# A change to a kernel

A Trainium2 kernel in raw Bass. Each change is traced through the code before it is run; then its result is given, and at the end why.

## The inputs

From the reference program:

~~~python
kernel_name = 'mk_conv_preact_d4_conv_nhwc64_r2_b68665'
~~~

The reference program's inputs, by name, type and shape:

~~~text
x: float32 [1, 256, 256, 32]
L0_conv_src_mask: int32 [1, 256]
L0_conv_norm_scale: float32 [32]
L0_conv_norm_bias: float32 [32]
L0_conv_Wl: float32 [32, 64]
L0_conv_bl: float32 [64]
L0_conv_Wr: float32 [32, 64]
L0_conv_br: float32 [64]
L0_conv_Wlg: float32 [32, 64]
L0_conv_blg: float32 [64]
L0_conv_Wrg: float32 [32, 64]
L0_conv_brg: float32 [64]
L0_conv_Wog: float32 [32, 64]
L0_conv_bog: float32 [64]
L0_conv_out_norm_scale: float32 [64]
L0_conv_out_norm_bias: float32 [64]
L0_conv_Wo: float32 [64, 32]
L0_conv_bo: float32 [32]
L1_conv_src_mask: int32 [1, 256]
L1_conv_norm_scale: float32 [32]
L1_conv_norm_bias: float32 [32]
L1_conv_Wl: float32 [32, 64]
L1_conv_bl: float32 [64]
L1_conv_Wr: float32 [32, 64]
L1_conv_br: float32 [64]
L1_conv_Wlg: float32 [32, 64]
L1_conv_blg: float32 [64]
L1_conv_Wrg: float32 [32, 64]
L1_conv_brg: float32 [64]
L1_conv_Wog: float32 [32, 64]
L1_conv_bog: float32 [64]
L1_conv_out_norm_scale: float32 [64]
L1_conv_out_norm_bias: float32 [64]
L1_conv_Wo: float32 [64, 32]
L1_conv_bo: float32 [32]
L2_conv_src_mask: int32 [1, 256]
L2_conv_norm_scale: float32 [32]
L2_conv_norm_bias: float32 [32]
L2_conv_Wl: float32 [32, 64]
L2_conv_bl: float32 [64]
L2_conv_Wr: float32 [32, 64]
L2_conv_br: float32 [64]
L2_conv_Wlg: float32 [32, 64]
L2_conv_blg: float32 [64]
L2_conv_Wrg: float32 [32, 64]
L2_conv_brg: float32 [64]
L2_conv_Wog: float32 [32, 64]
L2_conv_bog: float32 [64]
L2_conv_out_norm_scale: float32 [64]
L2_conv_out_norm_bias: float32 [64]
L2_conv_Wo: float32 [64, 32]
L2_conv_bo: float32 [32]
L3_conv_W_in: float32 [32, 128]
L3_conv_conv_w: float32 [64, 4]
L3_conv_conv_b: float32 [64]
L3_conv_W_x: float32 [64, 34]
L3_conv_W_dt: float32 [2, 64]
L3_conv_b_dt: float32 [64]
L3_conv_A_log: float32 [64, 16]
L3_conv_D_skip: float32 [64]
L3_conv_W_out: float32 [64, 32]
~~~

## The kernel

This version passes the check below. Parts that the changes do not touch are left out, as marked.

~~~python
from contextlib import ExitStack
import concourse.bass as bass
from concourse import mybir
P = 128
F32 = mybir.dt.float32
BF16 = mybir.dt.bfloat16
I32 = mybir.dt.int32
ALU = mybir.AluOpType
ACT = mybir.ActivationFunctionType
def mamba_layer(nc, shared, dt_dram, out):
    T, N = out.shape[2], out.shape[1]
    DM = 32
    D = 64
    TAPS = 4
    G = 4
    NG = N // G
    SUB = 2
    CHUNKS = NG // SUB
    HALF = SUB * T
    W = 2 * HALF
    DG = 8
    S = 2 * DG
    DA_RING = H_RING = 4
    DTB_RING = 4
    LAG = 3
    with ExitStack() as ctx:
        def sb(name, shape, dt=F32):
            return ctx.enter_context(nc.sbuf_tensor("m_" + name, shape, dt))
        def ps(name, shape, dt=F32):
            return ctx.enter_context(nc.psum_tensor("m_" + name, shape, dt))
        def sem(name):
# ... lines 32 to 38 stand in the diff
        gn_bias = sb("gn_bias", [P, 1])
        (avg, w_in, conv_w, w_z, wx_dt, w_dt, w_bc, w_out, w_skip, vecs, a_log, spread, gather) = (t for t, _ in shared.weights)
        w_conv = sb("w_conv", [P, TAPS // 2, P])
        w_dt2 = sb("w_dt2", [P, P])
# ... lines 43 to 52 stand in the diff
        cs = [sb(f"cs{q}", [P, W]) for q in range(2)]
        dtb = [sb(f"dtb{i}", [P, W]) for i in range(DTB_RING)]
        da = sb("da", [P, DA_RING, 2 * SUB, T])
        hs = sb("hs", [P, H_RING, W])
        gated = sb("gated", [P, W])
        fin = sb("fin", [P, HALF])
        pb = [ps(f"pb{i}", [P, W]) for i in range(2)]
        misc = [ps(f"misc{i}", [P, HALF]) for i in range(2)]
        py = [ps(f"py{q}", [P, HALF]) for q in range(2)]
        zeroed, stat_done, avg_done, gn_log, gn_ready = (
# ... lines 63 to 66 left out
        with nc.Block() as block:
            @block.scalar
            def _(a):
                a.wait_ge(w_ready, ALL_W)
                nc.scalar.activation(a_neg[:, :], a_log[:, :], ACT.Exp).then_inc(a_exp, 1)
                a.wait_ge(avg_done, 2)
                a.wait_ge(zeroed, 1)
                nc.scalar.activation(gn_scale[:, :], misc[0][:, 1:2], ACT.Ln, bias=eps[:, 0:1]).then_inc(gn_log, 1)
                a.wait_ge(gn_log, 1)
                nc.scalar.activation(gn_scale[:, :], gn_scale[:, :], ACT.Exp, scale=-0.5).then_inc(gn_ready, 1)
                a.wait_ge(wdt_ready, 1)
                nc.scalar.copy(w_dt2[:, :], misc[1][:, 0:P]).then_inc(wdt_copied, 1)
            @block.tensor
            def _(pe):
                pe.wait_ge(w_ready, ALL_W)
                nc.tensor.matmul(misc[1][:, 0:P], wx_dt[:, :], w_dt[:, :], start=True, stop=True).then_inc(wdt_ready, 1)
                pe.wait_ge(stat_done, 1)
                nc.tensor.matmul(misc[0][:, 0:1], avg[:, :], mean_var[:, 0:1], start=True, stop=True).then_inc(avg_done, 1)
                pe.wait_ge(stat_done, 2)
# ... lines 86 to 92 stand in the diff
                nc.vector.memset(da[:, :, :, 0:1], 0.0)
                v.wait_ge(w_ready, ALL_W)
                for t in range(TAPS // 2):
                    nc.vector.tensor_tensor(w_conv[:, t, :], w_in[:, :], conv_w[:, t, :], ALU.mult)
                v.wait_ge(a_exp, 1)
                nc.vector.tensor_scalar(a_neg[:, :], a_neg[:, :], -1.0, None, ALU.mult).then_inc(a_ready, 1)
                nc.vector.bn_aggr(mean_var[:, :], shared.stats[:, :, :]).then_inc(stat_done, 1)
                v.wait_ge(avg_done, 1)
                v.wait_ge(stat_done, 1)
                nc.vector.tensor_tensor(group_dev[:, 0:1], misc[0][:, 0:1], mean_var[:, 0:1], ALU.subtract).then_inc(a_ready, 1)
                v.wait_ge(a_ready, 2)
                nc.vector.scalar_tensor_tensor(group_dev[:, 1:2], group_dev[:, 0:1], group_dev[:, 0:1],
                                               mean_var[:, 1:2], ALU.mult, ALU.add).then_inc(stat_done, 1)
# ... lines 106 to 115 stand in the diff
        misc_used = [sem(f"misc_used{i}") for i in range(2)]
        dt_stored = [sem(f"dt_stored{i}") for i in range(2)]
        dtb_loaded = [sem(f"dtb_loaded{i}") for i in range(DTB_RING)]
# ... lines 119 to 155 stand in the diff
                for kind, op in table[name].get(s, []):
                    if kind not in kinds:
                        continue
                    if kind == NEXT2:
                        pre(k + 2, par, op)
                    elif kind == PRE:
                        pre(k + 1, 1 - par, op)
                    elif kind == OWN:
                        pre(k, par, op)
                    else:
                        post(k - 1, 1 - par, op)
            def chunk(k, par, kinds, first=False, last=False):
                for s in range(S):
                    steps(k, par, s, first, last)
                    share(k, par, kinds, s)
            for k, kinds in ((-2, (NEXT2,)), (-1, (PRE,)), (-1, (NEXT2,))):
                for s in range(S):
                    share(k, k % 2, kinds, s)
            chunk(0, 0, (NEXT2, PRE, OWN), first=True)
            with eng.Fori(1, CHUNKS - 4, 2) as k:
                chunk(k, 1, (NEXT2, PRE, OWN, POST))
                chunk(k + 1, 0, (NEXT2, PRE, OWN, POST))
            chunk(CHUNKS - 3, 1, (NEXT2, PRE, OWN, POST))
            chunk(CHUNKS - 2, 0, (PRE, OWN, POST))
            chunk(CHUNKS - 1, 1, (OWN, POST), last=True)
            if name == "tensor":
                steps(CHUNKS, 0, "drain", False, False)
            for s in range(S):
                share(CHUNKS, 0, (POST,), s)
        def half(q):
            return slice(q * HALF, (q + 1) * HALF)
        with nc.Block() as block:
            @block.tensor
            def _(pe):
                def pre(k, par, op):
                    if op == "x":
                        for q in range(2):
                            pe.wait_ge(xg_ready, 2 * k + q + 1)
                            if early(k, 1):
                                pe.wait_ge(xg_first, q + 1)
                            if not early(k, 1):
                                pe.wait_ge(misc_used[q], use(k, "x"))
                            for t in range(TAPS // 2):
                                m = nc.tensor.matmul(misc[q][:, :], w_conv[:, t, :], xg[par][:, q, :, t:t + T],
                                                     start=(t == 0), stop=(t == TAPS // 2 - 1))
                            m.then_inc(misc_ready[q], 1)
                    elif op == "z":
                        for q in range(2):
                            pe.wait_ge(misc_used[q], use(k, "z"))
                            nc.tensor.matmul(misc[q][:, :], w_z[:, :], xg[par][0:P // 2, q, :, TAPS - 1:TAPS - 1 + T],
                                             start=True, stop=True).then_inc(misc_ready[q], 1)
                    elif op == "dt":
                        for q in range(2):
                            pe.wait_ge(misc_used[q], use(k, "dt"))
                            nc.tensor.matmul(misc[q][:, :], w_dt2[:, :], act[par][:, half(q)],
                                             start=True, stop=True).then_inc(misc_ready[q], 1)
                    else:
                        b, q = "bc".index(op[0]), int(op[2])
                        for n in range(2):
                            pe.wait_ge(misc_used[n], use(k, op))
                        for n in range(2):
                            rows = slice(D * n, D * n + D)
                            nc.tensor.matmul(misc[n][:, :], w_bc[rows, b, :], act[par][rows, half(q)],
                                             start=True, stop=True).then_inc(misc_ready[n], 1)
                def sum_states(k, par, s):
                    g = S * k + s
                    q, dg = divmod(s, DG)
                    if dg == 0:
                        if not early(k, 1):
# ... lines 225 to 228 left out
                        nc.tensor.matmul(py[q][:, :], w_skip[:, :], act[par][:, half(q)], start=True, stop=False,
                                         skip_group_check=True)
                    pe.wait_ge(hc_ready, g + 1)
                    for n in range(2):
                        m = nc.tensor.matmul(py[q][D * n:D * n + D, :], gather[:, dg, :], hs[:, s % H_RING, half(n)],
                                             start=False, stop=(dg == DG - 1), skip_group_check=True)
                    m.then_inc(hc_used, 1)
                def steps(k, par, s, first, last):
                    if s == "drain":
                        for late in range(S - LAG, S):
                            sum_states(k - 1, 1 - par, late)
                        return
                    g = S * k + s
                    q, dg = divmod(s, DG)
                    if dg == 0:
                        pe.wait_ge(dtx_ready, 2 * k + q + 1)
                    if not (first and s < 2):
                        pe.wait_ge(h_ready, g - 1)
                    for n in range(2):
                        rows = slice(D * n, D * n + D)
                        m = nc.tensor.matmul(pb[s % 2][:, half(n)], spread[rows, dg, :], dtx[par][rows, half(q)],
                                             start=True, stop=True)
                    m.then_inc(b_ready, 1)
                    if s >= LAG:
                        sum_states(k, par, s - LAG)
                    elif not first:
                        sum_states(k - 1, 1 - par, S - LAG + s)
                def post(k, par, op):
                    pe.wait_ge(y_gated, 2 * k + 2)
                    for q in range(2):
                        m = nc.tensor.matmul(py[1][D * q:D * q + D, :], w_out[:, :], gated[:, half(q)],
                                             start=True, stop=True, skip_group_check=True)
                    m.then_inc(o_ready, 1)
                schedule(pe, "tensor", pre, steps, post)
            @block.scalar
            def _(a):
                a.preload_act_table_set("silu_and_others")
                a.wait_ge(shared.x_in, shared.X_LOADS)
                a.wait_ge(shared.x_in_pool, shared.X_LOADS_POOL)
                def take(k, par, q):
                    a.wait_ge(hc_used, S * k + DG * (q + 1))
                    if q == 0 and not early(k, 1):
                        a.wait_ge(o_ready, k)
                    nc.scalar.copy(gated[:, half(q)], py[q][:, :]).then_inc(y_taken, 1)
                def pre(k, par, op):
                    if op == "take0":
                        take(k, par, 0)
                    elif op in ("xg0", "xg1"):
                        q = int(op[2])
                        rows = slice(2 * DM * q, 2 * DM * q + 2 * DM)
                        if not early(k, 2):
                            a.wait_ge(misc_ready[q], use(k - 2, "z") + 1)
                        for shift in (0,) if early(k, 1) else (0, 2):
                            first = TAPS - 1 - shift
                            m = nc.scalar.activation(
                                xg[par][P // 4 * shift:P // 4 * shift + P // 2, q, :, first:first + T],
# ... lines 285 to 293 stand in the diff
                        for q in range(2):
# ... lines 295 to 303 stand in the diff
                            a.wait_ge(misc_ready[q], use(k, "z") + 1)
# ... lines 305 to 348 stand in the diff
                        if not early(k, 1):
                            a.wait_ge(busy, S * k if q else S * k - DG)
                        for n in range(2):
                            a.wait_ge(misc_ready[n], use(k, op) + 1)
                            nc.scalar.copy(dst[q][:, half(n)], misc[n][:, :]).then_inc(misc_used[n], 1)
                def decay(k, par, s, first):
                    g = S * k + s
                    a.wait_ge(dtb_loaded[s % DTB_RING], 16 * (S // DTB_RING * k + s // DTB_RING + 1))
                    if not (first and s < DA_RING):
                        a.wait_ge(h_ready, g - DA_RING + 1)
                    dg = s % DG
                    nc.scalar.activation(da[:, s % DA_RING, :, 1:T],
                                         dtb[s % DTB_RING][:, :].rearrange("p (r t) -> p r t", t=T)[:, :, 1:T],
                                         ACT.Exp, scale=a_neg[:, dg:dg + 1]).then_inc(da_ready, 1)
                def steps(k, par, s, first, last):
                    if first and s == 0:
                        decay(k, par, 0, True)
                    if s + 1 < S:
                        decay(k, par, s + 1, first)
                    elif not last:
                        decay(k + 1, 1 - par, 0, False)
                def post(k, par, op):
                    if op == "take1":
                        return take(k, par, 1)
                    a.wait_ge(fin_done, k + 1)
                    for g in range(G):
                        a.dma_start(out[:, bass.ds(SUB * k + g * NG, SUB), :],
                                    fin[DM * g:DM * g + DM, :].rearrange("p (n t) -> p n t", n=SUB)).then_inc(stored, 16)
                schedule(a, "scalar", pre, steps, post)
            @block.vector
            def _(v):
                def first_xg(q):
                    if q == 0:
                        v.wait_ge(shared.x_in, shared.X_LOADS)
                        v.wait_ge(shared.x_in_pool, shared.X_LOADS_POOL)
                        v.wait_ge(gn_ready, 2)
# ... lines 385 to 421 stand in the diff
                    if dg == 0:
                        v.wait_ge(misc_used[0], use(k, f"bq{q}") + 1)
                        v.wait_ge(misc_used[1], use(k, f"bq{q}") + 1)
                    v.wait_ge(b_ready, g + 1)
                    nc.vector.tensor_tensor(pb[s % 2][:, :], pb[s % 2][:, :], bs[q][:, :], ALU.mult).then_inc(u_done, 1)
                    v.wait_ge(u_done, g + 1)
                    v.wait_ge(da_ready, g + 1)
                    if not (first and s < H_RING):
                        v.wait_ge(hc_used, g - H_RING + 1)
                    nc.vector.tensor_tensor_scan(hs[:, s % H_RING, :], da[:, s % DA_RING, :, :].rearrange("p r t -> p (r t)"),
                                                 pb[s % 2][:, :], 0.0, ALU.mult, ALU.add).then_inc(h_ready, 1)
                def post(k, par, op):
                    v.wait_ge(o_ready, k + 1)
                    if not early(k, 1):
                        v.wait_ge(stored, 16 * G * k)
                    nc.vector.tensor_tensor(fin[:, :].rearrange("p (n t) -> p n t", n=SUB),
                                            py[1][:, :].rearrange("p (n t) -> p n t", n=SUB),
                                            xm[:, :, bass.ds(SUB * k, SUB)].rearrange("p t n -> p n t"),
                                            ALU.add).then_inc(fin_done, 1)
                schedule(v, "vector", pre, steps, post)
            @block.gpsimd
            def _(g_):
                def steps(k, par, s, first, last):
                    g = S * k + s
                    q, dg = divmod(s, DG)
                    if dg == 0:
                        g_.wait_ge(misc_used[0], use(k, f"cq{q}") + 1)
                        g_.wait_ge(misc_used[1], use(k, f"cq{q}") + 1)
                    g_.wait_ge(h_ready, g + 1)
                    nc.gpsimd.tensor_tensor(hs[:, s % H_RING, :], hs[:, s % H_RING, :], cs[q][:, :],
                                            ALU.mult).then_inc(hc_ready, 1)
                def gate(k, par, q):
                    g_.wait_ge(y_taken, 2 * k + q + 1)
                    g_.wait_ge(misc_used[q], use(k, "z") + 1)
                    nc.gpsimd.tensor_tensor(gated[:, half(q)], gated[:, half(q)], act[par][:, W + q * HALF:W + (q + 1) * HALF],
                                            ALU.mult).then_inc(y_gated, 1)
# ... lines 458 to 479 stand in the diff
                def steps(k, par, s, first, last):
                    g = S * k + s
                    q, dg = divmod(s, DG)
                    if s == 0:
                        sp.wait_ge(dt_stored[par], stores_of(k, par))
                    elif not (first and s < DTB_RING):
                        sp.wait_ge(da_ready, g - DTB_RING + 1)
                    rows = dt_dram[par, q, DG * dg:DG * dg + DG, :, :].rearrange("d n c -> d (n c)")
                    sp.dma_start(dtb[s % DTB_RING][:, :],
                                 bass.AP(rows.tensor, rows.offset, [[0, P // DG], [W, DG], [1, W]])
                                 ).then_inc(dtb_loaded[s % DTB_RING], 16)
                schedule(sp, "sync", None, steps, None)
                sp.wait_ge(stored, 16 * G * CHUNKS)
ROWS = COLS = 256
C = 32
HID = 64
BAND = 4
TAPS_B = 2 * BAND + 1
UNIT = 512
HALFROWS = 32
UNITS = 16
LAYERS = 3
TRI_W = ("w_r", "w_rg", "w_l", "w_lg", "w_og")
DIAG = HALFROWS * TAPS_B
# ... lines 504 to 507 left out
def triangle_layers(nc, w, scratch, x3, shared):
    left_dram, corner_dram, r_dram, v_dram = scratch
    LEFT = 2 * TAPS_B * HID
    T_RING, G_RING, SQ_RING, W_RING = 6, 4, 4, 3
    with ExitStack() as ctx:
        def sb(name, shape, dt=F32):
            return ctx.enter_context(nc.sbuf_tensor("t_" + name, shape, dt))
# ... lines 515 to 522 left out
        gate = sb("gate", [P, G_RING, UNIT])
# ... lines 524 to 539 left out
        bias, mean_var, group_dev, eps = (small[:, a:b] for a, b in ((0, 5), (5, 7), (7, 9), (9, 11)))
# ... lines 541 to 559 left out
        def tile_rows(t, row):
            return bass.AP(t.tensor, t.offset + row * HID * COLS, [[COLS, P], [2 * HID * COLS, 2], [1, COLS]])
        def pair(t, p):
            return t[2 * C * p:2 * C * p + 2 * C]
        def gate_slot(i):
            if i < G_RING:
                return gate[:, i, :]
# ... lines 567 to 572 left out
        in_block1 = {n: (b, i) for b, blk in enumerate(BLOCKS1) for i, n in enumerate(blk)}
        in_block3 = {n: (b, i) for b, blk in enumerate(BLOCKS3) for i, n in enumerate(blk)}
        TILES = 68
        KINDS = ("c1", "weights", "lt", "bc1", "bc3", "a1", "left", "a3", "gate1", "val1", "v1", "v3", "y1", "y2", "root1", "root3", "band")
        def plan():
            steps = [{k: [] for k in KINDS} for _ in range(90)]
            for n in A3:
                for kind, lag in (("a1", 0), ("gate1", 12), ("val1", 13)):
                    steps[n + lag][kind].append(n)
                steps[max(n // 2 * 2 - 1, 0)]["c1"].append(n)
                steps[n // 2 * 2 + 10]["bc1"].append(n)
                steps[n // 4 * 4 + 4]["v1"].append(n)
                steps[A3_STEP[n]]["a3"].append(n)
                steps[A3_STEP[n // 2 * 2 + 1] + 1]["v3"].append(n)
                steps[A3_STEP[n] + 1]["y1"].append(n)
                steps[A3_STEP[n + 1] + 1 if n + 1 in A3 else A3_STEP[n] + 2]["y2"].append(n)
# ... lines 589 to 731 left out
        use, at, release = numbering()
# ... lines 733 to 754 left out
        def tile_free(eng, key):
# ... lines 756 to 759 left out
            if kind == "r":
                eng.wait_ge(tile_stored[at[before]], use[l, "stored", n, p])
            else:
                eng.wait_ge(full[2], use[l, "y1", n])
        X_GROUP = lambda n: 0 if n < 16 else 1 if n < 24 else 2 if n < 28 else 3
        def hand_over(eng, lo, hi, groups=range(COLS // HID), arrived=shared.x_in):
# ... lines 766 to 768 left out
        with nc.Block() as block:
            @block.sync
            def _(sp):
                for part in range(4):
                    o = 16 * COLS * part
                    sp.dma_start(xc[:, BAND + o:BAND + o + 16 * COLS], w["x_cm"][:, o:o + 16 * COLS]).then_inc(x_loaded[part], 16)
                def store_right(l, n):
                    for p in range(2):
                        sp.wait_ge(free[2 + p], use[l, "val", n, p])
# ... lines 778 to 780 left out
                def out_stored(l, q):
                    for slot in range(W_RING):
                        sp.wait_ge(win_stored[slot], use[l, "outs", q][slot])
                def load_out(l, n):
# ... lines 785 to 790 left out
                    for p in range(2):
# ... lines 792 to 796 left out
                        sp.dma_start(tile[:, slot, :].rearrange("q (r k) -> q r k", r=2), src).then_inc(tile_loaded[slot], 16)
                def store_window(l, q):
                    slot = at[l, "chunk", q]
                    t = 2 * q + 1
                    for tt in (t - 1, t):
                        sp.wait_ge(free[band_bank(tt)], use[l, "band", tt])
# ... lines 803 to 812 left out
                def store_x(n):
                    sp.wait_ge(x_done, 2 * UNITS * (LAYERS - 1) + n + 1)
# ... lines 815 to 818 left out
                for l in range(LAYERS):
                    if l > 0:
                        sp.wait_ge(full[3], use[l - 1, "y2", 2 * UNITS - 1])
                        sp.wait_ge(free[3], use[l - 1, "y2", 2 * UNITS - 1])
                    for dst, name in layer_loads:
                        sp.dma_start(dst[tuple(slice(None) for _ in dst.shape)], w[f"l{l}_{name}"]).then_inc(w_loaded, 16)
                    for s, st in enumerate(STEPS):
# ... lines 826 to 832 left out
                        if l == LAYERS - 1:
                            if s == 61:
                                t = TILES - 1
                                sp.wait_ge(full[band_bank(t)], use[l, "band", t])
                                for dst, name in shared.weights:
                                    sp.dma_start(dst[tuple(slice(None) for _ in dst.shape)], w[name]).then_inc(shared.w_in, 16)
# ... lines 839 to 841 left out
                sp.wait_ge(x_stored[3], 16 * 4 * 4)
                hand_over(sp, first_row(28, 0), first_row(16, 1))
            @block.tensor
            def _(pe):
# ... lines 846 to 858 left out
                def bias_columns(l):
                    pe.wait_ge(w_loaded, ALL_W * (l + 1))
                    wait_bank(3, (l, "bias"))
# ... lines 862 to 919 left out
                def project(l, kind, n, mat, first, flip=0):
                    for p in range(2):
                        wait_bank(first + p, (l, kind, n, p))
                    for g in range(4):
# ... lines 924 to 928 left out
                        if g % 2 == 1:
                            m.then_inc(full[first + p], 1)
# ... lines 931 to 937 left out
                def spread_rstd(l, n):
                    rows, i = rstd_rows(l, "root1", n)
# ... lines 940 to 955 left out
                for l in range(LAYERS):
                    prepare(l)
                    for s, st in enumerate(STEPS):
# ... lines 959 to 1021 left out
                        for n in st["bc3"]:
                            rows, i = rstd_rows(l, "root3", n)
# ... lines 1024 to 1029 left out
            def _(a):
# ... lines 1031 to 1038 left out
                def norm_root(l):
# ... lines 1040 to 1043 left out
                    nc.scalar.activation(gn_scale[:, :], bank[1][:, 0:1], ACT.Ln, bias=eps[:, 0:1]).then_inc(free[1], 1)
                    a.wait_ge(free[1], use[l, "dev"])
                    nc.scalar.activation(gn_scale[:, :], gn_scale[:, :], ACT.Exp, scale=-0.5).then_inc(gn_rs, 1)
# ... lines 1047 to 1051 left out
                def root(l, kind, b, rows):
# ... lines 1053 to 1058 left out
                    nc.scalar.activation(rstd[0:rows, k % 2, :], bank[6][0:rows, :], ACT.Ln, bias=eps[0:rows, 1:2]).then_inc(log_done, 1)
                    a.wait_ge(log_done, k)
                    nc.scalar.activation(rstd[0:rows, k % 2, :], rstd[0:rows, k % 2, :], ACT.Exp, scale=-0.5).then_inc(rstd_done, 1)
                def left_side(l, part):
                    for w_ in range(2) if part == 0 else ():
                        a.wait_ge(full[2 + w_], use[l, "ldiag", w_])
                        nc.scalar.activation(xd[:, w_, :], bank[2 + w_][:, 0:DIAG], ACT.Identity, bias=norm_b[:, 0:1])
                        nc.scalar.activation(sd[:, w_, :], bank[2 + w_][:, 0:DIAG], ACT.Square, bias=norm_b[:, 0:1]).then_inc(free[2 + w_], 1)
                    for w_ in range(2) if part == 1 else ():
                        tables(LOGS)
                        a.wait_ge(full[4 + w_], use[l, "lvar", w_])
                        nc.scalar.activation(sd[:, w_, :], bank[4 + w_][:, 0:DIAG], ACT.Ln, bias=eps[:, 1:2]).then_inc(free[4 + w_], 1)
                        a.wait_ge(free[4 + w_], use[l, "lvar", w_])
                        nc.scalar.activation(sd[:, w_, :], sd[:, w_, :], ACT.Exp, scale=-0.5).then_inc(lroot_done, 1)
                    if part in (2, 3):
                        tables(SIGS)
                        a.wait_ge(bias_done, l + 1)
                        for p in range(2):
# ... lines 1077 to 1079 left out
                            nc.scalar.activation(sl[:, p, :], bank[4 + p][:, 0:DIAG], ACT.Sigmoid, bias=bias[:, 2:3]).then_inc(free[4 + p], 1)
# ... lines 1081 to 1092 left out
                def open_gates(l, n):
                    for p in range(2):
# ... lines 1095 to 1097 left out
                        nc.scalar.activation(gate_slot(at[key]), bank[4 + p][:, :], ACT.Sigmoid, bias=bias[:, 4:5]).then_inc(free[4 + p], 1)
                for l in range(LAYERS):
                    norm_root(l)
                    a.wait_ge(free[2], use[l, "shift"])
                    for st in STEPS:
# ... lines 1103 to 1106 left out
                        for n in st["a1"]:
# ... lines 1108 to 1110 left out
                            nc.scalar.activation(xn_unit(n), bank[n % 2][:, :], ACT.Identity, bias=norm_b[:, 0:1]).then_inc(free[n % 2], 1)
# ... lines 1112 to 1131 left out
                        for n in st["gate1"]:
                            tables(SIGS)
                            for p in range(2):
                                key = (l, "sig", n, p)
                                a.wait_ge(full[4 + p], use[l, "gate", n, p])
                                gate_free(key)
                                nc.scalar.activation(gate[:, at[key], :], bank[4 + p][:, :], ACT.Sigmoid, bias=bias[:, 3:4]).then_inc(free[4 + p], 1)
# ... lines 1139 to 1146 left out
            def _(v):
# ... lines 1148 to 1156 left out
                def prepare(l):
# ... lines 1158 to 1162 left out
                    nc.vector.tensor_tensor(group_dev[:, 0:1], bank[0][:, 0:1], mean_var[:, 0:1], ALU.subtract).then_inc(free[0], 1)
                    v.wait_ge(free[0], use[l, "mean"])
                    nc.vector.scalar_tensor_tensor(group_dev[:, 1:2], group_dev[:, 0:1], group_dev[:, 0:1],
                                                   mean_var[:, 1:2], ALU.mult, ALU.add).then_inc(stat_done, 1)
                    v.wait_ge(consts, 16 * len(const_loads))
                    v.wait_ge(gn_rs, l + 1)
                    nc.vector.tensor_scalar(norm_w[:, :], center32[:, :], gn_scale[:, 0:1], None, ALU.mult).then_inc(gn_out, 1)
                    v.wait_ge(full[2], use[l, "shift"])
                    nc.vector.tensor_scalar(norm_b[:, :], bank[2][:, 0:1], -1.0, None, ALU.mult).then_inc(free[2], 1)
                def scale_weights(l):
                    v.wait_ge(w_loaded, ALL_W * (l + 1))
                    v.wait_ge(full[3], use[l, "bias"])
                    nc.vector.tensor_tensor(bias[:, :], bank[3][:, 0:5], vec64[:, 0:5], ALU.add).then_inc(free[3], 1)
                    v.wait_ge(free[3], use[l, "bias"])
# ... lines 1177 to 1180 left out
                    nc.vector.tensor_scalar(w_ob[:, :], w_o[:, :], vec64[:, 6:7], None, ALU.mult).then_inc(mask_done, 1)
                    v.wait_ge(mask_done, l + 1)
                    nc.vector.tensor_scalar(w_o[:, :], w_o[:, :], vec64[:, 5:6], None, ALU.mult).then_inc(w_scaled, 1)
                def left_side(l, part):
                    for w_ in range(2) if part == 1 else ():
                        v.wait_ge(lroot_done, 2 * l + w_ + 1)
                        nc.vector.tensor_tensor(xd[:, w_, :], xd[:, w_, :], sd[:, w_, :], ALU.mult).then_inc(lnorm_done, 1)
# ... lines 1188 to 1203 left out
                    for again in range(2):
                        nc.vector.tensor_tensor(l4, l4, mask_rows[:, :, BAND:BAND + 1].to_broadcast(
                            [P, P, TAPS_B]), ALU.mult).then_inc(l_masked, 1)
                        v.wait_ge(l_masked, 3 * l + 1 + again)
                    nc.vector.tensor_tensor(l4, l4, mask_rows, ALU.mult).then_inc(l_masked, 1)
                def normalize(l, n):
                    b = bc1_bank(n)
                    v.wait_ge(full[b], use[l, "bc1", n])
                    nc.vector.tensor_tensor(xn_unit(n), xn_unit(n), bank[b][:, :], ALU.mult).then_inc(free[b], 1)
                def band(l, t):
# ... lines 1214 to 1218 left out
                    nc.vector.tensor_tensor(vwin[:, slot, UNIT * j:UNIT * j + UNIT].rearrange("p (h k) -> p h k", k=COLS),
                                            bank[b][:, :].rearrange("p (h k) -> p h k", k=COLS),
                                            mask_k[:, :].unsqueeze(1).to_broadcast([P, 2, COLS]), ALU.mult).then_inc(free[b], 1)
# ... lines 1222 to 1366 left out
def _layout(f):
# ... lines 1368 to 1390 left out
    for g in range(4):
        p, half = divmod(g, 2)
# ... lines 1393 to 1400 left out
    for layer in range(3):
# ... lines 1402 to 1412 left out
        rows = np.stack([np.concatenate([rows_of(p, half)[w_].reshape(8, 2, 2)[:, odd].reshape(-1)
                                         for w_ in range(2) for odd in range(2) for p in range(2)]) for half in range(2)])
        rows = padded[rows[:, :, None] + np.arange(TAPS_B)]
# ... lines 1416 to 1451 left out
        self.xm = self.big[:, :].rearrange("p (t n) -> p t n", t=ROWS)
# ... lines 1453 to 1483 left out
    dt_dram = nc.dram_tensor("dt_rows", (2, 2, 64, 2, 512), F32, kind="Internal").ap()
# ... lines 1485 to 1487 left out
~~~

## The check

Each version is built for the chip and then run in the instruction-level simulator with its race detector on. The run must end, and the outputs must be finite and agree with the reference within bounds. A version can fail by a data race, a semaphore race, a deadlock, NaN or inf, wrong values, a read of memory that it has not written, or a refusal by the build. The simulator fills memory that was never written with NaN and refuses most reads of bytes that still belong to an earlier tile. The race detector takes semaphore waits and drains, with what follows from them, as order. Queue order serves between TensorE's matmuls and transposes, except in the row-tile case below; on another engine it does not order a compute instruction's write after an earlier compute instruction's read, whatever the distance. It also counts as data races, when nothing orders them, two engines on one PSUM bank and 32-partition quadrant, reads included; two matmuls from different row tiles of one tiling mode into one bank and quadrant; and two Pool instructions in which different Q7 cores both read or both write the same 16 partitions, the cores being counted from each operand's start partition. A wait on an engine's compute instruction covers its earlier compute instructions. Most reads of SBUF or PSUM bytes last written under another tensor's name are refused, padding included.

## Change 1, to the kernel above

~~~diff
--- before.py
+++ after.py
@@ -32,7 +32,6 @@
             return ctx.enter_context(nc.semaphore("m_" + name))
         xm = shared.xm
         eps = sb("eps", [P, 1])
-        minus_one = sb("minus_one", [P, 1])
         mean_var = sb("mean_var", [P, 2])
         group_dev = sb("group_dev", [P, 2])
         gn_scale = sb("gn_scale", [P, 1])
@@ -43,10 +42,7 @@
         conv_b, b_dt = (vecs[:, i:i + 1] for i in range(2))
         a_neg = sb("a_neg", [P, DG])
         xg = [sb(f"xg{i}", [P, 2, SUB, TAPS - 1 + T]) for i in range(2)]
-        sp_u = sb("sp_u", [P, W])
         act = [sb(f"act{i}", [P, 2 * W]) for i in range(2)]
-        sp_x = sb("sp_x", [P, W])
-        sp_v = sb("sp_v", [P, W])
         dt = sb("dt", [P, W])
         dtx = [sb(f"dtx{i}", [P, W]) for i in range(2)]
         bs = [sb(f"bs{q}", [P, W]) for q in range(2)]
@@ -86,7 +82,6 @@
                 nc.tensor.matmul(misc[0][:, 1:2], avg[:, :], group_dev[:, 1:2], start=True, stop=True).then_inc(avg_done, 1)
             @block.vector
             def _(v):
-                nc.vector.memset(minus_one[:, :], -1.0)
                 nc.vector.memset(eps[:, :], 1e-5).then_inc(zeroed, 1)
                 for i in range(2):
                     nc.vector.memset(xg[i][:, :, :, 0:TAPS - 1], 0.0)
@@ -106,10 +101,10 @@
                 v.wait_ge(gn_ready, 1)
                 nc.vector.scalar_tensor_tensor(gn_bias[:, :], misc[0][:, 0:1], -1.0, gn_scale[:, :],
                                                ALU.mult, ALU.mult).then_inc(gn_ready, 1)
-        names = ("xg_ready", "xg_first", "sp_abs", "sp_exp", "sp_relu", "sp_ln", "sp_sum", "sp_act_done", "sp_loss", "sp_log", "dt_ready", "dtx_ready",
+        names = ("xg_ready", "xg_first", "dtx_ready",
                  "b_ready", "da_ready", "u_done", "h_ready", "hc_ready", "hc_used",
                  "y_taken", "y_gated", "o_ready", "fin_done", "stored")
-        (xg_ready, xg_first, sp_abs, sp_exp, sp_relu, sp_ln, sp_sum, sp_act_done, sp_loss, sp_log, dt_ready, dtx_ready,
+        (xg_ready, xg_first, dtx_ready,
          b_ready, da_ready, u_done, h_ready, hc_ready, hc_used,
          y_taken, y_gated, o_ready, fin_done, stored) = map(sem, names)
         misc_ready = [sem(f"misc_ready{i}") for i in range(2)]
@@ -119,37 +114,29 @@
         NEXT2, PRE, OWN, POST = "next2", "pre", "own", "post"
         def early(k, n):
             return isinstance(k, int) and k < n
-        FIRST_USE = {"x": 0, "dt": 1, "z": 2, "bq0": 3, "cq0": 4}
-        USE = {"x": 0, "bq1": 1, "cq1": 2, "dt": 3, "z": 4, "bq0": 5, "cq0": 6}
+        FIRST_USE = {op: i for i, op in enumerate(("x", "z", "dt", "bq0", "cq0"))}
+        USE = {op: i for i, op in enumerate(("bq1", "cq1", "x", "z", "dt", "bq0", "cq0"))}
+        OWN_USE = ("bq1", "cq1")
         def use(k, name):
             if early(k, 1) and name in FIRST_USE:
                 return FIRST_USE[name]
-            body = k if name in ("bq1", "cq1") else k - 1
+            body = k if name in OWN_USE else k - 1
             if isinstance(k, int) and body == CHUNKS - 1:
-                return len(FIRST_USE) + len(USE) * body + ("bq1", "cq1").index(name)
+                return len(FIRST_USE) + len(USE) * body + OWN_USE.index(name)
             return len(FIRST_USE) + len(USE) * body + USE[name]
         def stores_of(k, par):
             return 16 * k + (16 if par else 32)
         SHARES = {
-            "tensor": {0: [(PRE, "x")], 2: [(OWN, "bq1")], 4: [(OWN, "cq1")], 5: [(PRE, "dt")],
-                       8: [(PRE, "z"), (POST, "out")], 9: [(PRE, "bq0")], 11: [(PRE, "cq0")]},
-            "scalar": {1: [(PRE, "silu_x")], 3: [(OWN, "bq1")], 4: [(POST, "take1")], 5: [(OWN, "cq1")],
-                       6: [(PRE, "dt0"), (PRE, "dt1"), (PRE, "sp_abs")], 7: [(PRE, "sp_exp"), (PRE, "sp_ln"), (PRE, "sp_sum")],
-                       8: [(PRE, "sp_back"), (PRE, "sp_relu")], 9: [(PRE, "silu_z")], 10: [(PRE, "bq0")], 12: [(PRE, "cq0"), (OWN, "take0")],
-                       13: [(NEXT2, "xg0")], 14: [(POST, "store"), (PRE, "dt_rows")], 15: [(NEXT2, "xg1")]},
+            "tensor": {1: [(OWN, "bq1")], 3: [(OWN, "cq1")], 5: [(PRE, "x"), (PRE, "z")], 7: [(PRE, "dt")],
+                       8: [(POST, "out")], 9: [(PRE, "bq0")], 11: [(PRE, "cq0")]},
+            "scalar": {2: [(OWN, "bq1")], 4: [(POST, "take1"), (OWN, "cq1")], 6: [(PRE, "silu")], 8: [(PRE, "dt")], 9: [(PRE, "dt_rows")],
+                       10: [(PRE, "bq0")], 12: [(PRE, "cq0"), (OWN, "take0")], 13: [(NEXT2, "xg0")], 14: [(POST, "store")], 15: [(NEXT2, "xg1")]},
             "vector": {9: [(POST, "out")]},
-            "gpsimd": {5: [(POST, "gate1")], 13: [(OWN, "gate0")], 7: [(PRE, "loss0"), (PRE, "log0")], 8: [(PRE, "dt0"), (PRE, "loss1")],
-                       9: [(PRE, "log1"), (PRE, "dt1")], 10: [(PRE, "dtx0")], 11: [(PRE, "dtx1")]},
+            "gpsimd": {5: [(POST, "gate1")], 9: [(PRE, "dtx0")], 10: [(PRE, "dtx1")], 13: [(OWN, "gate0")]},
             "sync": {},
         }
         FIRST_X = {"vector": {13: [(NEXT2, "xg0")], 15: [(NEXT2, "xg1")]}}
-        FIRST = {
-            "scalar": {1: [(PRE, "silu_x")], 6: [(PRE, "dt0"), (PRE, "dt1"), (PRE, "sp_abs")], 7: [(PRE, "sp_exp"), (PRE, "sp_ln")],
-                       8: [(PRE, "dt_rows")], 9: [(PRE, "silu_z")], 10: [(PRE, "bq0")], 12: [(PRE, "cq0")]},
-            "vector": {7: [(PRE, "sp_sum"), (PRE, "sp_back"), (PRE, "sp_relu"), (PRE, "loss0"), (PRE, "loss1")],
-                       8: [(PRE, "log0"), (PRE, "log1"), (PRE, "dt0"), (PRE, "dt1"), (PRE, "dtx0"), (PRE, "dtx1")]},
-            "gpsimd": {},
-        }
+        FIRST = {"vector": {9: [(PRE, "dtx0"), (PRE, "dtx1")]}, "gpsimd": {}}
         def schedule(eng, name, pre, steps, post):
             def share(k, par, kinds, s):
                 table = FIRST if kinds == (PRE,) and k == -1 and name in FIRST else FIRST_X if isinstance(k, int) and k == -2 and name in FIRST_X else SHARES
@@ -285,9 +272,8 @@
                                 xm[rows, :, bass.ds(SUB * k, SUB)].rearrange("p t n -> p n t"),
                                 ACT.Identity, bias=gn_bias[rows, 0:1], scale=gn_scale[rows, 0:1])
                         m.then_inc(xg_ready, 1)
-                    elif op == "silu_x":
-                        if not early(k, 1):
-                            a.preload_act_table_set("silu_and_others")
+                    elif op == "silu":
+                        a.preload_act_table_set("silu_and_others")
                         if not early(k, 2):
                             a.wait_ge(hc_used, S * (k - 1) - DG + 1)
                             a.wait_ge(dtx_ready, 2 * k - 2)
@@ -295,9 +281,6 @@
                             a.wait_ge(misc_ready[q], use(k, "x") + 1)
                             nc.scalar.activation(act[par][:, half(q)], misc[q][:, :], ACT.Silu,
                                                  bias=conv_b).then_inc(misc_used[q], 1)
-                        a.preload_act_table_set("natural_log_exp_and_others")
-                    elif op == "silu_z":
-                        a.preload_act_table_set("silu_and_others")
                         if not early(k, 2):
                             a.wait_ge(y_gated, 2 * k - 2)
                         for q in range(2):
@@ -305,44 +288,23 @@
                             nc.scalar.activation(act[par][:, W + q * HALF:W + (q + 1) * HALF], misc[q][:, :],
                                                  ACT.Silu).then_inc(misc_used[q], 1)
                         a.preload_act_table_set("natural_log_exp_and_others")
-                    elif op in ("dt0", "dt1"):
-                        q = int(op[2])
-                        a.wait_ge(misc_ready[q], use(k, "dt") + 1)
+                    elif op == "dt":
+                        a.preload_act_table_set("softplus")
                         if not early(k, 1):
-                            a.wait_ge(dt_ready, 2 * k)
-                        nc.scalar.activation(sp_x[:, half(q)], misc[q][:, :], ACT.Identity, bias=b_dt).then_inc(misc_used[q], 1)
+                            a.wait_ge(dtx_ready, 2 * k)
+                            a.wait_ge(dt_stored[1 - par], stores_of(k - 1, 1 - par))
+                        for q in range(2):
+                            a.wait_ge(misc_ready[q], use(k, "dt") + 1)
+                            nc.scalar.activation(dt[:, half(q)], misc[q][:, :], ACT.Softplus, bias=b_dt).then_inc(misc_used[q], 1)
+                        a.preload_act_table_set("natural_log_exp_and_others")
                     elif op == "dt_rows":
-                        a.wait_ge(dt_ready, 2 * k + 2)
-                        if not early(k, 1):
-                            a.wait_ge(da_ready, S * k - DTB_RING + 1)
+                        for q in range(2):
+                            a.wait_ge(misc_used[q], use(k, "dt") + 1)
+                        if not early(k, 2):
+                            a.wait_ge(da_ready, S * (k - 1))
                         for n in range(2):
                             a.dma_start(dt_dram[par, :, :, n, :].rearrange("q d c -> d q c"),
                                         dt[D * n:D * n + D, :].rearrange("d (q c) -> d q c", q=2)).then_inc(dt_stored[par], 16)
-                    elif op == "sp_abs":
-                        for q in range(2):
-                            a.wait_ge(misc_used[q], use(k, "dt") + 1)
-                        if not early(k, 1):
-                            a.wait_ge(sp_loss, 2 * k)
-                        nc.scalar.activation(sp_u[:, :], sp_x[:, :], ACT.Abs).then_inc(sp_abs, 1)
-                    elif op == "sp_exp":
-                        a.wait_ge(sp_abs, k + 1)
-                        nc.scalar.activation(sp_u[:, :], sp_u[:, :], ACT.Exp, scale=-1.0).then_inc(sp_exp, 1)
-                    elif op == "sp_ln":
-                        a.wait_ge(sp_exp, k + 1)
-                        if not early(k, 1):
-                            a.wait_ge(dtx_ready, 2 * k)
-                            a.wait_ge(dt_stored[1 - par], stores_of(k - 1, 1 - par))
-                        nc.scalar.activation(dt[:, :], sp_u[:, :], ACT.Ln, bias=1.0).then_inc(sp_ln, 1)
-                    elif op == "sp_sum":
-                        if not early(k, 1):
-                            a.wait_ge(sp_log, 2 * k)
-                        nc.scalar.activation(sp_v[:, :], sp_u[:, :], ACT.Identity, bias=1.0).then_inc(sp_sum, 1)
-                    elif op == "sp_back":
-                        a.wait_ge(sp_sum, k + 1)
-                        nc.scalar.activation(sp_v[:, :], sp_v[:, :], ACT.Identity, bias=minus_one[:, 0:1]).then_inc(sp_act_done, 1)
-                    elif op == "sp_relu":
-                        a.wait_ge(sp_abs, k + 1)
-                        nc.scalar.activation(sp_x[:, :], sp_x[:, :], ACT.Relu).then_inc(sp_relu, 1)
                     else:
                         dst, busy = ((bs, u_done), (cs, hc_ready))["bc".index(op[0])]
                         q = int(op[2])
@@ -385,37 +347,14 @@
                     rows = slice(2 * DM * q, 2 * DM * q + 2 * DM)
                     nc.vector.tensor_scalar(xg[0][P // 2:P, q, :, 1:1 + T], xm[rows, :, 0:SUB].rearrange("p t n -> p n t"),
                                             gn_scale[rows, 0:1], gn_bias[rows, 0:1], ALU.mult, ALU.add).then_inc(xg_first, 1)
-                def first_dt(op):
-                    q = int(op[-1]) if op[-1] in "01" else 0
-                    cols = half(q)
-                    if op == "sp_sum":
-                        v.wait_ge(sp_exp, 1)
-                        nc.vector.tensor_scalar(sp_v[:, :], sp_u[:, :], 1.0, None, ALU.add).then_inc(sp_sum, 1)
-                    elif op == "sp_back":
-                        v.wait_ge(sp_sum, 1)
-                        nc.vector.tensor_scalar(sp_v[:, :], sp_v[:, :], -1.0, None, ALU.add).then_inc(sp_act_done, 1)
-                    elif op == "sp_relu":
-                        v.wait_ge(sp_abs, 1)
-                        nc.vector.tensor_scalar(sp_x[:, :], sp_x[:, :], 0.0, None, ALU.max).then_inc(sp_relu, 1)
-                    elif op[:-1] == "loss":
-                        v.wait_ge(sp_act_done, 1)
-                        nc.vector.tensor_tensor(sp_v[:, cols], sp_v[:, cols], sp_u[:, cols], ALU.subtract).then_inc(sp_loss, 1)
-                    elif op[:-1] == "log":
-                        v.wait_ge(sp_ln, 1)
-                        v.wait_ge(sp_loss, q + 1)
-                        nc.vector.tensor_tensor(dt[:, cols], dt[:, cols], sp_v[:, cols], ALU.subtract).then_inc(sp_log, 1)
-                    elif op[:-1] == "dt":
-                        v.wait_ge(sp_log, q + 1)
-                        v.wait_ge(sp_relu, 1)
-                        nc.vector.tensor_tensor(dt[:, cols], dt[:, cols], sp_x[:, cols], ALU.add).then_inc(dt_ready, 1)
-                    else:
-                        v.wait_ge(dt_ready, q + 1)
-                        nc.vector.tensor_tensor(dtx[0][:, cols], dt[:, cols], act[0][:, cols], ALU.mult).then_inc(dtx_ready, 1)
+                def first_dtx(q):
+                    v.wait_ge(misc_used[q], use(0, "dt") + 1)
+                    nc.vector.tensor_tensor(dtx[0][:, half(q)], dt[:, half(q)], act[0][:, half(q)], ALU.mult).then_inc(dtx_ready, 1)
                 def pre(k, par, op):
                     if op in ("xg0", "xg1"):
                         first_xg(int(op[2]))
                     else:
-                        first_dt(op)
+                        first_dtx(int(op[3]))
                 def steps(k, par, s, first, last):
                     g = S * k + s
                     q, dg = divmod(s, DG)
@@ -458,22 +397,9 @@
                 def pre(k, par, op):
                     if op == "gate0":
                         return gate(k, par, 0)
-                    q = int(op[-1])
-                    i = 2 * k + q + 1
-                    cols = half(q)
-                    if op[:-1] == "loss":
-                        g_.wait_ge(sp_act_done, k + 1)
-                        nc.gpsimd.tensor_tensor(sp_v[:, cols], sp_v[:, cols], sp_u[:, cols], ALU.subtract).then_inc(sp_loss, 1)
-                    elif op[:-1] == "log":
-                        g_.wait_ge(sp_loss, i)
-                        nc.gpsimd.tensor_tensor(dt[:, cols], dt[:, cols], sp_v[:, cols], ALU.subtract).then_inc(sp_log, 1)
-                    elif op[:-1] == "dt":
-                        g_.wait_ge(sp_log, i)
-                        g_.wait_ge(sp_relu, k + 1)
-                        nc.gpsimd.tensor_tensor(dt[:, cols], dt[:, cols], sp_x[:, cols], ALU.add).then_inc(dt_ready, 1)
-                    else:
-                        g_.wait_ge(dt_ready, i)
-                        nc.gpsimd.tensor_tensor(dtx[par][:, cols], dt[:, cols], act[par][:, cols], ALU.mult).then_inc(dtx_ready, 1)
+                    q = int(op[3])
+                    g_.wait_ge(misc_used[q], use(k, "dt") + 1)
+                    nc.gpsimd.tensor_tensor(dtx[par][:, half(q)], dt[:, half(q)], act[par][:, half(q)], ALU.mult).then_inc(dtx_ready, 1)
                 schedule(g_, "gpsimd", pre, steps, lambda k, par, op: gate(k, par, 1))
             @block.sync
             def _(sp):
~~~

### Trace

1. Hunks in order.
- `minus_one` is dropped, with its memset.
- `sp_u`, `sp_x`, `sp_v` go; `dt` stays at `[P, W]`.
- The semaphore list loses the `sp_*` names and `dt_ready`.
- `FIRST_USE` and `USE` are reordered and `OWN_USE` is named; these index `misc_ready` and `misc_used` for banks `misc[0..1]`.
- `SHARES` moves x and z to PE step 5, dt to PE step 7, silu to scalar step 6, dt to scalar step 8, `dt_rows` to step 9, and dtx to Pool steps 9 and 10. `FIRST` keeps only the vector dtx and an empty Pool table.
- Scalar `silu` merges the x and z halves. `dt` becomes one `ACT.Softplus` per half from PSUM. `dt_rows` waits on `misc_used` and on `da_ready` at `S * (k - 1)`.
- Vector gets `first_dtx`; Pool's shares keep only dtx and the gates.

2. Does the PE issue order match the use numbers? In the prologue, k=-1 with PRE calls `pre(0, ...)`. PE order is x, z at 5, dt at 7, bq0 at 9, cq0 at 11, giving uses 0,1,2,3,4, as in `FIRST_USE`. Chunk 0 then issues bq1 (5), cq1 (6), then for k=1 x (7), z (8), dt (9), bq0 (10), cq0 (11). `use(1,"x")` = 5+0+2 = 7, and `use(1,"dt")` = 9. In chunk 1, bq1 = 5+7 = 12. Each operation touches both banks once, so both counters agree. For the last chunk only bq1 and cq1 remain, 5+7*body+0 and +1. The numbering holds.

3. Does scalar release the banks in that order? Scalar runs bq1 at 2, cq1 at 4, silu (x then z) at 6, dt at 8, bq0 at 10, cq0 at 12. The same seven, in the same order. With no scalar entry in `FIRST`, the prologue uses `SHARES`: silu, dt, dt_rows, bq0, cq0. PE z for k=0 waits `misc_used` at 1, after silu of x. Matched.

4. PE step 5 now stalls inside z until scalar step 6: can this close a cycle? Take middle chunk k, with k'=k+1. Scalar step 6 first runs `decay(7)`, needing `h_ready` 16k+4, so vector through step 3; PE issued those matmuls before its step 5. Silu then waits `y_gated` at 2k'-2 = 2k, which is gate1 of chunk k-1 at Pool step 5. Pool step 5 needs `h_ready` 16k+6: vector step 5 needs `b_ready` 16k+6, issued by PE's step function before its share, `da_ready` 16k+6 from scalar step 4, and `hc_used` 16k+2, from PE's sum of state 1 at step 4. Gate1 needs `y_taken` from scalar step 4, whose `hc_used` 16k comes from PE steps 0 to 2. All precede the stall; no cycle there.

5. Scalar step 8: `decay(9)` needs `h_ready` 16k+6, available as above. The dt matmul at PE step 7 waits both silus and `h_ready` 16k+6. `dtx_ready` at 2k' counts dtx through chunk k, and `dt_stored[1 - par]` belongs to the store of chunk k, issued one chunk earlier. PE bq0 at 9 waits scalar 8; scalar bq0 at 10 needs `decay(11)`, `h_ready` 16k+8, so vector step 7, and PE step 7 feeds it. Pool dtx at 9 waits only scalar 8. PE cq0 at 11 waits scalar 10; scalar cq0 at 12 wants `hc_ready` 16k+8, reached by then. These run through.

6. Is xg overwritten early? `xg` for k+2 waits `misc_ready[q]` at `use(k,"z")+1`. For k=1: 8+1 = 9, and the ninth matmul group is z of chunk 1. The x matmuls stand before z on PE and a wait covers earlier instructions. Chunk 0 uses `use(0,"z")+1` = 2, also z. Ordered.

7. Is act overwritten early? For k'>=2, `hc_used` at 16(k'-1)-7 = 16(k'-2)+9 lies after the skip matmul of half 1 (state 8). PE's bq1 and cq1 readers are earlier on PE. `dtx_ready` at 2k'-2 covers the dtx reads of chunk k'-2, and `y_gated` at 2k'-2 covers both gates. Both halves are protected.

8. The new dt traffic: Softplus writes `dt[:, half(q)]` and increments `misc_used[q]`. Pool, or vector for k=0, waits `use(k,"dt")+1` before reading that half; the act half was written earlier on scalar. The store waits both counters. The next write waits `dtx_ready` (k'=1: 2, the two vector products) and `dt_stored[0]` at `stores_of(0,0)` = 32, two DMAs of 16. For odd k=1, 16+16 = 32 on the other semaphore; for k=2, 32+32 = 64. Every read of dt is closed.

9. The relaxed `dt_rows` wait: was `S * k - DTB_RING + 1` needed? Rows at parity par were last read for chunk k-2. `da_ready` at `S * (k - 1)` means all 16 decays of chunk k-2 ran, each behind its `dtb_loaded`. For k=2 that is 16, before 64 can be reached on `dt_stored[0]`, so sync's earlier wait at 32 has passed too. k=0 and 1 touch fresh parities. No DRAM race.

10. dtx written by Pool at chunk k'-1 step 9: its PE readers are in chunk k'-2. Pool already waited `h_ready` beyond them, which follows `b_ready` in order. `dtx_ready` gets two vector increments, then Pool's; Pool's first follows `h_ready` 10 in chunk 0, after PE has passed its wait for 2. No mixed increments.

11. Removed names: printed uses of `minus_one`, `sp_*` and `dt_ready` are all gone. The memset of `eps` still increments `zeroed`. Lines 63 to 66 and 225 to 228 are left out and cannot be checked. SBUF use shrinks.

12. Is Softplus legal? Input is PSUM, output SBUF fp32, bias `[P,1]`: ordinary ACTIVATE operands. The Trainium skill's ScalarE page says a function missing from the active set gives garbage without a fault; the code preloads "softplus" first and restores "natural_log_exp_and_others" before the next decay's Exp. Silu likewise is preloaded unconditionally. Whether a set of that name exists, and how accurate its table is, the Trainium skill does not say. This stays open as a refusal risk, or a smaller value risk. Algebraically, max(x,0)+log(1+exp(-|x|)) is softplus, so values agree.

13. Weighing: order, counts and lifetimes all close; the only open item is the function and its set name. The riskiest new access is the Pool read of `dt` right after scalar's write, closed by `g_.wait_ge(misc_used[q], use(k, "dt") + 1)`. The forecast is a pass, with a build refusal over Softplus ranked next.

Verdict before the run: it passes the check (chance of passing: 70 in 100).

### Result

The version failed with a data race.

~~~text
RaceCondition: Single-core race (core 0)
WRITE(m_dtb0) without proper synchronization with prior op WRITE(m_dtb0) that updates m_dtb_loaded0 to 64, but this WRITE only waited on m_dtb_loaded0 >= 48. Both are SDMA packets (numbered per (queue, engine) ring, over the whole run, in the order their producers registered them): prior is packets on HWDGE queue of SP (qSPDynamicHW) engines 0,1,2,3,4,5,6,7,8,9,10,11,12,13,14,15 (#681 on engine 0); current is packets on HWDGE queue of SP (qSPDynamicHW) engines 0,1,2,3,4,5,6,7,8,9,10,11,12,13,14,15 (#685 on engine 0): same ring (engine 0), but no packet from #681 up to (not including) #685 carr [cut]
Prior Instruction I-17208 :  SP DMACopy wait:S[m_da_ready]>=9 out=[dt.float32@m_dtb0_set:[[1024, 128], [1, 1], [1, 1024]]] in=[dt.float32@dt_rows_set+98304:[[0, 16], [1024, 8], [1, 1024]]] queue=qSPDynamicHW mode=Copy oob_is_err=True cce_op=AluOpType.bypass single_packet=False ant_dge_precooked=False  update:S[m_dtb_loaded0]+=16
Current Instruction I-17225 :  SP DMACopy wait:S[m_dt_stored1]>=R[SP_tmp_17222] out=[dt.float32@m_dtb0_set:[[1024, 128], [1, 1], [1, 1024]]] in=[dt.float32@dt_rows_set+131072:[[0, 16], [1024, 8], [1, 1024]]] queue=qSPDynamicHW mode=Copy oob_is_err=True cce_op=AluOpType.bypass single_packet=False ant_dge_precooked=False  update:S[m_dtb_loaded0]+=16
  F
~~~

## Trying a fix

Two loads into `dtb[0]` are unordered. The prior one waits `da_ready` at 9: g = 12 of chunk 0, taking `dtb_loaded[0]` to 64. The current one is g = 16, state 0 of chunk 1. The printed arithmetic is sound, but for s == 0 sync waits only `dt_stored[par]`, and the `elif` skips the ring wait. Earlier, `dt_rows` waited `da_ready` at `S * k - DTB_RING + 1`, 13 for k=1, so `dt_stored[1]` implied decay 12. The change relaxed that wait to `S * (k - 1)` and skips it for k < 2; step 9 of the trace weighed only DRAM. Sync itself must wait for decay g - 4 at s == 0. Restoring the old wait would block scalar: at step 9 only decays through 10 are issued. States 1 to 3 keep their wait. The message is cut after "carr".

~~~diff
--- before.py
+++ after.py
@@ -409,5 +409,5 @@
                     if s == 0:
                         sp.wait_ge(dt_stored[par], stores_of(k, par))
-                    elif not (first and s < DTB_RING):
+                    if not (first and s < DTB_RING):
                         sp.wait_ge(da_ready, g - DTB_RING + 1)
                     rows = dt_dram[par, q, DG * dg:DG * dg + DG, :, :].rearrange("d n c -> d (n c)")
~~~

At g = 16 sync now waits `da_ready` at 13. Decay 12 follows `dtb_loaded[0]` at 64, so both the old write and its read are closed, in every later chunk too. Scalar issues decay 12 at step 11 from a load sync made at s = 12, so no cycle appears. Chunk 0 stays exempt through `first`. The store's DRAM reuse remains covered. The remaining risk is a hidden race or Softplus values out of bounds; the build has already accepted the function. Chance of passing: 84 in 100.

The patched version passed the check.

The pass confirms the cure: in the simulator, with the race detector on, the `dtb` race is gone, no second fault shows, and the `ACT.Softplus` values stay within bounds. The patched version was not run on a chip. Sync gives up loading state 0 of the next chunk before decay 12, an overlap the kernel before the change did not have either. Moving `dt_rows` back to scalar step 14 with its old wait would also order the slot, but takes back part of the change.

## Why change 1 failed

A ring slot may be reloaded only after its last load has landed and been read, and here, where scalar reads what sync loads, a completion wait is to supply that order. The Trainium skill's DMA page says that the writes of two DMAs on one engine are not ordered without it, and that two in flight on one semaphore can fill each other's count. Before the change sync inherited that wait through the store of `dt_rows`. A chip would be exposed too: decay 12 may also read the next chunk's rows.

The trace in hindsight. Step 9 went wrong. It asked whether `S * k - DTB_RING + 1` was needed, but tested only the DRAM rows and ended "No DRAM race." That finding stands for the rows as far as it goes; the assumption was that the wait guarded nothing else. `DTB_RING` in the removed expression names the SBUF ring. Running sync from s=15 of chunk 0 (wait 12) to s=0 of chunk 1 would have left decay 12 unordered with the load into `dtb[0]`.

Its phrase "each behind its `dtb_loaded`" also leans on a count that two loads in flight could share. Step 13, "order, counts and lifetimes all close", repeats the gap: no step took up the life of a `dtb` slot. The Softplus risk that steps 12 and 13 ranked next did not occur: the failing version already reached the simulator, and the patched version passed on values as well.

To carry over. When a wait is weakened or its instruction moved earlier, list every queue that waits on that instruction's semaphore, and check which buffer reuse (here the first ring slot of the next chunk) had relied on the old wait through it.
